# A change to a kernel

A Trainium2 kernel in Tile. Each change is traced through the code before it is run; then its result is given, and at the end why.

## The inputs

From the reference program:

~~~python
kernel_name = 'mk_xattn_ffn_d1_seqx_r4_61b588'
~~~

The reference program's inputs, by name, type and shape:

~~~text
x: float32 [4, 1024, 256]
ctx_1024: float32 [4, 77, 256]
fside_Bx16_0: float32 [4, 16]
L0_xattn_ln1_w: float32 [256]
L0_xattn_ln1_b: float32 [256]
L0_xattn_ln2_w: float32 [256]
L0_xattn_ln2_b: float32 [256]
L0_xattn_Wq: float32 [256, 1024]
L0_xattn_Wkv: float32 [256, 2048]
L0_xattn_Wout: float32 [1024, 256]
L0_ffn_Wr: float32 [256, 9]
L0_ffn_Wg: float32 [9, 256, 704]
L0_ffn_Wu: float32 [9, 256, 704]
L0_ffn_Wd: float32 [9, 704, 256]
~~~

## The kernel

This version passes the check below. Parts that the changes do not touch are left out, as marked.

~~~python
from contextlib import ExitStack
import concourse.bass as bass
import concourse.tile as tile
from concourse import mybir
from concourse.masks import make_identity
from concourse._compat import with_exitstack
F32 = mybir.dt.float32
I32 = mybir.dt.int32
U32 = mybir.dt.uint32
AF = mybir.ActivationFunctionType
ALU = mybir.AluOpType
AX = mybir.AxisListType
P = 128
EPS = 1e-5
NOWHERE = 1 << 20
@with_exitstack
def kernel_body(
    ctx: ExitStack,
    tc: tile.TileContext,
    x: bass.AP,
    ctx_in: bass.AP,
    fside: bass.AP,
# ... lines 23 to 34 left out
):
    nc = tc.nc
    B, N, D = x.shape
    J = ctx_in.shape[1]
    H = fside.shape[1]
    INNER = wq.shape[1]
    DH = INNER // H
    E, _, FF = wg.shape
    C = D // P
    NP = H // 2
    TOK = B * N
    TB = 512
    NS = TB // P
    NG = TOK // TB
    GPB = N // TB
    NF = FF // P
    FT = FF - NF * P
    HJ = H * J
    JA = 64
    JR = J - JA
    NR = 2
    HR = H // NR
    KC = NP + NR
    W = 16
    N2 = NP // 2
    NA = KC * P
    KT = KC + C
    Q = 32
    NQ = P // Q
    N_SUB = NG * NS
    LAG = 3
    DE = D + E
    HB = TB // J
    banks = [(h, min(HB, H - h)) for h in range(0, H, HB)]
    assert banks[-1][1] * J + E <= TB
    assert N2 == 4
    assert FT == 64 and DH == 64 and C == 2 and JR <= W and H * W == NR * P and B * W == JA
    ATT_SCALE = DH**-0.5
    V = P // 4
    QMAX = (2 * TOK + E * (V - 1)) // V
    QMIN = 2 * TOK // V
    NPAIR, EARLY, QUADS, ONES, FLEX, QUART = 26, 6, 6, 7, 5, 2
    PAIRS = NPAIR - EARLY - 2 * QUADS
    PARTS = {"early": 1, "quad": 1, "quad2": 1, "pair": 1, "one": 1, "flex": 2, "quart": 4}
    assert QMAX == 8 * NPAIR + 4 * (ONES + FLEX + QUART)
    assert QMIN - 7 * E > 8 * (NPAIR - 2) and QMIN - 8 * (NPAIR - 1) > 6 * E
    assert NPAIR - EARLY - E > 2 * (QUADS - 1)
    assert QMIN - 8 * NPAIR - 3 * E > 4 * (ONES - 2) and 2 * FLEX >= E + 1 and 4 * QUART >= E - 1
    LP = TOK + 3 * P
    WORDS = 4
    ROWS = E * LP + (ONES + 1) * P
    assert ROWS % P == 0 and LP % 2 == 0
    G_EARLY = NG - 4
    assert E * (2 * P - 1) + 2 * P * (EARLY - 1) < 2 * G_EARLY * TB
    x_v = x.flatten_outer_dims().rearrange("(g p s) d -> g p s d", p=P, s=NS)
    out_r = out.flatten_outer_dims()
    out_v = out_r.rearrange("(g p s) d -> g p s d", p=P, s=NS)
    ctx.enter_context(tc.manual_schedule())
    const = ctx.enter_context(tc.tile_pool(name="const", bufs=1))
    dram = ctx.enter_context(tc.tile_pool(name="dram", bufs=1, space=bass.MemoryType.DRAM))
    y_d = dram.tile([TOK, D], F32, name="y_d")
    u_d = dram.tile([P, NP * DE], F32, name="u_d")
    a_d = [dram.tile([P, KT * P], F32, name=f"a_d{i}") for i in range(2)]
    list_d = dram.tile([ROWS, WORDS], I32, name="list_d")
    ident = const.tile([P, P], F32, name="ident")
    make_identity(nc, ident)
    eps_t = const.tile([P, 1], F32, name="eps_t")
    nc.vector.memset(eps_t, EPS)
    ones = const.tile([P, P], F32, name="ones")
    nc.vector.memset(ones, 1.0)
    seen = const.tile([P, E], F32, name="seen")
    nc.vector.memset(seen, 0.0)
    tab = ctx.enter_context(tc.tile_pool(name="tab", bufs=1))
    ps_mm = ctx.enter_context(tc.tile_pool(name="ps_mm", bufs=5, space=bass.MemoryType.PSUM))
    ps_sc = ctx.enter_context(tc.tile_pool(name="ps_sc", bufs=1, space=bass.MemoryType.PSUM))
    assert len(banks) == 3
    stat = ctx.enter_context(tc.tile_pool(name="stat", bufs=4))
    halves = [ExitStack() for _ in range(2)]
    ctx.enter_context(halves[1])
    attention = ctx.enter_context(ExitStack())
    BH = B // 2
    def strips(out, left, right, **kw):
        for a in range(0, P, Q):
            nc.tensor.matmul(out[a : a + Q], left(a), right, **kw)
    def mm_tile(name):
        return ps_mm.tile([P, TB], F32, tag="mm", name=name)
    turn_of = [0]
    def bank_tile(name):
        turn_of[0] = (turn_of[0] + 1) % 8
        if turn_of[0] < 5:
            return mm_tile(name)
        k = turn_of[0] - 5
        return ps_sc.tile([P, TB], F32, tag=f"sc{k}", name=name)
    def evict(k, dst, src):
        if k % 2:
            nc.vector.tensor_copy(dst, src)
        else:
            nc.scalar.copy(dst, src)
    g_half, u_half = {}, {}
    for i in (1, 0):
        apool = halves[i].enter_context(tc.tile_pool(name=f"apool{i}", bufs=1))
        g_half[i] = apool.tile([P, BH, C, HJ + E], F32, name=f"g{i}")
        u_half[i] = apool.tile([P, BH, KC, DE], F32, name=f"u{i}")
    g_sb = [g_half[b // BH][:, b % BH] for b in range(B)]
    u_sb = [u_half[b // BH][:, b % BH] for b in range(B)]
    WARM = 6
    idle = u_half[0][:, 0, 0, :D]
    nc.vector.memset(idle, 0.0)
    def warm(ks):
        for k in ks:
            nc.tensor.matmul(
                bank_tile(f"warm{k}")[:, :D], idle[:, :P], idle, start=True, stop=True
            )
    warm(range(2 * WARM // 3))
    rank = const.tile([P, NS, E], F32, name="rank")
    base = const.tile([P, NS, E], F32, name="base")
# ... lines 151 to 153 left out
    def moments(src, n, name):
        k = src.shape[1]
        st = stat.tile([P, k, 6], F32, tag="bn", name=f"bn_{name}")
        mv = stat.tile([P, k, 2], F32, tag="mv", name=f"mv_{name}")
        for i in range(k):
            nc.vector.bn_stats(st[:n, i, :], src[:n, i, :])
        for i in range(k):
            nc.vector.bn_aggr(mv[:n, i, :], st[:n, i, :])
        return mv
    pools = {}
    zs, an_of, lines = [], [], []
    def open_attention():
        for name, bufs in (("qpool", 2), ("rpool", 2)):
            pools[name] = attention.enter_context(tc.tile_pool(name=name, bufs=bufs, side="right"))
        q = pools["qpool"]
        zs.extend(q.tile([P, D], F32, name=f"z{i}", bufs=1) for i in range(2))
        an_of.append(q.tile([P, KT * P], F32, name="an", bufs=1))
        for z in zs + [an_of[0][:, NA:]]:
            nc.gpsimd.memset(z[:, D - 1 : D], 1.0)
        for i in range(3):
            lines.append(
                [q.tile([P, NS, WORDS], F32, name=f"line{i}_{k}", bufs=1) for k in range(2)]
            )
            for t in lines[-1]:
                nc.gpsimd.memset(t.bitcast(I32), NOWHERE)
        for an in an_of:
            nc.gpsimd.memset(an[:, H * JA : NA], 0.0)
    xg = {}
    pools["xpool"] = attention.enter_context(tc.tile_pool(name="xpool", bufs=4, side="right"))
    def load_x(g):
        xg[g] = pools["xpool"].tile([P, NS, D], F32, tag="x", name=f"x{g}")
        nc.sync.dma_start(out=xg[g], in_=x_v[g])
    zscale, zstats = {}, {}
    def query_stats(g, s):
        if g not in zstats:
            zstats[g] = stat.tile([P, NS, 6], F32, tag="bnq", name=f"bn_q{g}", bufs=2)
        return nc.vector.bn_stats(zstats[g][:, s, :], xg[g][:, s, :])
    def query_variance(g):
        st = zstats.pop(g)
        mv = stat.tile([P, NS, 2], F32, tag="mvq", name=f"mv_q{g}", bufs=3)
        for s in range(NS):
            nc.vector.bn_aggr(mv[:, s, :], st[:, s, :])
        var = stat.tile([P, NS], F32, tag="qvar", name=f"qvar{g}")
        nc.vector.tensor_scalar(var, mv[:, :, 1], 1.0 + EPS, EPS * EPS, ALU.mult, ALU.add)
        zscale[g] = [mv, var]
    def query_root(g):
        sd = stat.tile([P, NS], F32, tag="qsd", name=f"qsd{g}")
        nc.scalar.activation(sd, zscale[g][1], AF.Sqrt)
        zscale[g].append(sd)
    def off_mean(name, g, mv, r):
        o = stat.tile([P, NS], F32, tag=name, name=f"{name}{g}")
        nc.vector.scalar_tensor_tensor(o, mv[:, :, 0], -1.0, r, ALU.mult, ALU.mult)
        return o
    def query_scale(g):
        mv, _, sd = zscale[g]
        r = stat.tile([P, NS], F32, tag="qr", name=f"qr{g}")
        nc.vector.reciprocal(r, sd)
        zscale[g] = (off_mean("qo", g, mv, r), r, sd)
    zTs, exs, sms, lgs, aTs, nmx, fstats, pscs = {}, {}, {}, {}, {}, {}, {}, {}
    def query(i):
        g, s = divmod(i, NS)
        o, r, _ = zscale[g]
        z = zs[i % 2] if i < LAG else an_of[0][:, NA:]
        nc.scalar.activation(
            z[:, : D - 1], xg[g][:, s, : D - 1], AF.Identity,
            bias=o[:, s : s + 1], scale=r[:, s : s + 1],
        )
    def query_turn(i):
        z = zs[i % 2]
        pz = mm_tile(f"pz{i}")
        for c in range(C):
            nc.tensor.transpose(pz[:, c * P : (c + 1) * P], z[:, c * P : (c + 1) * P], ident)
        zT = zTs[i] = pools["qpool"].tile([P, C, P], F32, tag="zT", name=f"zT{i}")
        nc.scalar.copy(zT.rearrange("p c t -> p (c t)"), pz[:, : C * P])
    def turned_query(i, c):
        if i < LAG:
            return lambda a: zTs[i][:, c, a : a + Q]
        return lambda a: aTs[i - LAG][:, a // Q, KC + c, :]
    def scores(i, k):
        h, n = banks[k]
        if k == 0:
            nmx[i] = stat.tile([P, H], F32, tag="mx", name=f"mx{i}")
        psc = pscs[k] = ps_sc.tile([P, TB], F32, tag=f"sc{k}", name=f"psc{i}_{k}")
        w = n * J + (E if h + n == H else 0)
        for c in range(C):
            strips(
                psc[:, :w], turned_query(i, c), g_sb[i // NS // GPB][:, c, h * J : h * J + w],
                start=(c == 0), stop=(c == C - 1),
            )
        nc.vector.tensor_reduce(
            nmx[i][:, h : h + n], psc[:, : n * J].rearrange("p (h j) -> p h j", h=n), AX.X,
            ALU.max, negate=True,
        )
    def exponentials(i, k):
        h, n = banks[k]
        if k == 0:
            exs[i] = pools["qpool"].tile([P, H, J], F32, tag="ex", name=f"ex{i}")
            sms[i] = stat.tile([P, H], F32, tag="sm", name=f"sm{i}")
        for q in range(n):
            nc.scalar.activation(
                exs[i][:, h + q, :], pscs[k][:, q * J : (q + 1) * J], AF.Exp,
                bias=nmx[i][:, h + q : h + q + 1], accum_out=sms[i][:, h + q : h + q + 1],
            )
    def queries_logits(i):
        g, s = divmod(i, NS)
        if s == 0:
            lgs[g] = pools["rpool"].tile([P, NS, E], F32, tag="lg", name=f"lg{g}")
        n = banks[-1][1] * J
        nc.scalar.activation(
            lgs[g][:, s, :], pscs[len(banks) - 1][:, n : n + E], AF.Copy,
            scale=zscale[g][2][:, s : s + 1],
        )
    def attention_weights(i):
        ex, sm = exs.pop(i), sms.pop(i)
        rs = stat.tile([P, H], F32, tag="rs", name=f"rs{i}")
        nc.vector.reciprocal(rs, sm)
        an = an_of[0]
        nc.vector.tensor_tensor(
            an[:, : H * JA].rearrange("p (h j) -> p h j", h=H), ex[:, :, 0:JA],
            rs.unsqueeze(2).to_broadcast([P, H, JA]), ALU.mult,
        )
        four = H // N2
        nc.vector.tensor_tensor(
            an[:, H * JA : NA].rearrange("p (m w n) -> p n m w", w=W, n=N2)[:, :, :, :JR],
            ex[:, :, JA:J].rearrange("p (n m) j -> p n m j", n=N2),
            rs.rearrange("p (n m) -> p n m", n=N2).unsqueeze(3).to_broadcast([P, N2, four, JR]),
            ALU.mult,
        )
    def weights_turn(i):
        turned = pools["qpool"].tile([P, NQ, KT, Q], F32, tag="anT", name=f"anT{i}", bufs=1)
        nc.vector.transpose(turned, an_of[0].rearrange("p (k q t) -> p q k t", q=NQ, t=Q))
        nc.sync.dma_start(out=a_d[i % 2], in_=turned.rearrange("p q k t -> p (q k t)"))
    def weights_back(i):
        aT = aTs[i] = pools["qpool"].tile([P, NQ, KT, Q], F32, tag="aT", name=f"aT{i}")
        there = a_d[i % 2]
        by_key = there.rearrange("(a i) (q m) -> q i a m", i=Q, q=NQ)
        for q in range(NQ):
            nc.sync.dma_start(
                out=aT[q * Q : (q + 1) * Q].rearrange("i a k t -> i a (k t)"), in_=by_key[q]
            )
    pos = {}
    def values(i):
        b = i // NS // GPB
        aT = aTs.pop(i)
        po = pos[i] = mm_tile(f"po{i}")
        for n in range(KC):
            strips(
                po[:, :DE], lambda a: aT[:, a // Q, n, :], u_sb[b][:, n, :],
                start=(n == 0), stop=(n == KC - 1),
            )
    def attended(i):
        g, s = divmod(i, NS)
        po = pos.pop(i)
        nc.vector.tensor_tensor(xg[g][:, s, :], po[:, :D], xg[g][:, s, :], ALU.add)
        nc.vector.tensor_tensor(lgs[g][:, s, :], po[:, D:DE], lgs[g][:, s, :], ALU.add)
    def residual_stats(i):
        g, s = divmod(i, NS)
        if s == 0:
            fstats[g] = stat.tile([P, NS, 6], F32, tag="bnf", name=f"bn_f{g}", bufs=2)
        nc.vector.bn_stats(fstats[g][:, s, :], xg[g][:, s, :])
    vsides = ExitStack()
    vside = vsides.enter_context(tc.tile_pool(name="vside", bufs=1))
    with ExitStack() as kvs:
        kside = kvs.enter_context(tc.tile_pool(name="kside", bufs=1))
        crows = kside.tile([2, D], F32, name="crows")
        frows = kside.tile([2, B, NP], F32, name="frows")
# ... lines 320 to 322 left out
        junk = const.tile([P, 1], F32, name="junk")
        nc.scalar.activation(junk, eps_t, AF.Sqrt)
        wrow = kside.tile([P, D], F32, name="wrow")
        wq_sb = kside.tile([P, C, INNER], F32, name="wq_sb")
        wk_sb = kside.tile([P, C, INNER], F32, name="wk_sb")
        QT = 4
        brow = vside.tile([P, NP // QT, B * J], F32, name="brow")
        wv_sb = vside.tile([P, C, INNER], F32, name="wv_sb")
        wo_sb = vside.tile([P, NP, DE], F32, name="wo_sb")
        assert B == NS
        cx, cn = (pools["xpool"].tile([P, B, D], F32, tag="x", name=n) for n in ("cx", "cn"))
# ... lines 334 to 347 left out
        nrow = kside.tile([1, D], F32, name="nrow")
        nc.gpsimd.dma_start(out=nrow, in_=ln2_w.rearrange("(o d) -> o d", o=1))
        qb = kside.tile([P, C, P // QT], F32, name="qb")
        nc.gpsimd.memset(qb, 0.0)
        nc.gpsimd.dma_start(out=qb[:, :, 0], in_=ln2_b.rearrange("(c p) -> p c", p=P))
        wr_sb = vside.tile([P, C, E], F32, name="wr_sb")
        wr_last = vside.tile([P, E], F32, name="wr_last")
        nc.gpsimd.dma_start(out=wr_sb, in_=wr.rearrange("(c p) e -> p c e", p=P))
        nc.gpsimd.dma_start(out=wr_last, in_=wr[D - 1 : D, :].to_broadcast([P, E]))
        cst = kside.tile([P, B, 6], F32, name="cst")
        cmv = kside.tile([P, B, 2], F32, name="cmv")
# ... lines 359 to 362 left out
        csd = kside.tile([P, B], F32, name="csd")
        cr = kside.tile([P, B], F32, name="cr")
        cm = kside.tile([P, B], F32, name="cm")
        nc.scalar.activation(csd[:J], cmv[:J, :, 1], AF.Sqrt, bias=eps_t[:J])
        wqT = kside.tile([P, NP, D], F32, name="wqT")
        cT = vside.tile([P, C, B * J], F32, name="cT")
        cwb = kside.tile([P, C, 2], F32, name="cwb")
        warm(range(2 * WARM // 3, WARM))
        two = kside.tile([2, 2, P // 2], F32, name="two")
        nc.vector.tensor_copy(two, ident[:2, :2].unsqueeze(2).to_broadcast([2, 2, P // 2]))
        def turn_queries(k):
            pt = bank_tile(f"pwq{k}")
            for n in range(2):
                for c in range(C):
                    nc.tensor.transpose(
                        pt[:, n * D + c * P : n * D + (c + 1) * P],
                        wq_sb[:, c, (2 * k + n) * P : (2 * k + n + 1) * P], ident,
                    )
            return pt
        wlast = kside.tile([P, NP], F32, name="wlast")
        def scale_queries(k, pt):
            two = slice(2 * k, 2 * k + 2)
            nc.vector.tensor_tensor(
                wqT[:, two, :], pt.rearrange("p (n d) -> p n d", n=2),
                wrow.unsqueeze(1).to_broadcast([P, 2, D]), ALU.mult,
            )
            nc.vector.tensor_scalar(wlast[:, two], wqT[:, two, D - 1], -1.0, None, ALU.mult)
        def take_last(k):
            for n in (2 * k, 2 * k + 1):
                nc.scalar.activation(
                    wqT[:, n, :], wqT[:, n, :], AF.Identity, bias=wlast[:, n : n + 1]
                )
# ... lines 395 to 432 left out
        shift = kside.tile([P, NP, B], F32, name="shift")
        scale1 = kside.tile([P, NP, B], F32, name="scale1")
        def rows_to_all():
            pfs, pw = bank_tile("pfs"), bank_tile("pw")
            nc.tensor.matmul(
                pfs[:, : B * NP], two.rearrange("r t p -> r (t p)"),
                frows.rearrange("r b n -> r (b n)"), start=True, stop=True,
            )
            nc.tensor.matmul(pw[:, :D], ones[:1, :], nrow, start=True, stop=True)
            nc.scalar.copy(wrow, pw[:, :D])
            heads = pfs[:, : B * NP].rearrange("p (b n) -> p n b", b=B)
            nc.vector.tensor_scalar(scale1, heads, ATT_SCALE, ATT_SCALE, ALU.mult, ALU.add)
            nc.vector.tensor_scalar(shift, heads, ATT_SCALE, None, ALU.mult)
        warm(range(WARM, WARM + 1))
        cfold_all = kside.tile([P, NP, P // QT], F32, name="cfold")
        nc.vector.memset(cfold_all, 0.0)
        cfold = cfold_all[:, :, : 2 * B].rearrange("p n (t b) -> p n t b", t=2)
        def place_of(n, t):
            k, q = divmod(n, N2)
            return (2 * q + t) * 2 + k
        crow = kside.tile([P, D], F32, name="crow")
        cq = kside.tile([P, NP], F32, name="cq")
        def small_offsets():
            pcq = bank_tile("pcq")
            for c in range(C):
                for q in range(QT):
                    nc.tensor.matmul(
                        pcq[q * P // QT : (q + 1) * P // QT, :D], qb[:, c, :],
                        wq_sb[:, c, q * quarter : (q + 1) * quarter],
                        start=(c == 0), stop=(c == C - 1),
                    )
            return pcq
        TURN = NP - NP // 2
        kT = kside.tile([P, NP, B * J], F32, name="kT")
        kTs = kside.tile([P, NP, B * J], F32, name="kTs")
# ... lines 468 to 499 left out
        def turn_offsets():
            pt = bank_tile("pcqt")
            for k in range(2):
                nc.tensor.transpose(
                    pt[:, k * P : (k + 1) * P], crow[:, k * P : (k + 1) * P], ident
                )
            return pt
        def take_offsets(pt):
            nc.vector.tensor_copy(
                cq.rearrange("p (q k) -> p q k", k=2),
                pt[:, : 2 * P].rearrange("p (k q r) -> p q k r", k=2, q=QT)[:, :, :, 0],
            )
        def fold_offsets():
            for t in range(2):
                half = slice(64 * t, 64 * t + 64)
                nc.vector.tensor_tensor(
                    cfold[half, :, t, :], scale1[half],
                    cq[half].unsqueeze(2).to_broadcast([64, NP, B]), ALU.mult,
                )
                nc.vector.tensor_tensor(
                    cfold[half, :, t, :], cfold[half, :, t, :], shift[half], ALU.add
                )
        wz = vside.tile([P, C, E], F32, name="wz")
        WC = 32
        wc_all = vside.tile([P, C, WC], F32, name="wc")
        nc.vector.memset(wc_all, 0.0)
        wc = wc_all[:, :, :E]
        mean = vside.tile([P, E], F32, name="mean")
        def router_mean():
            pm = bank_tile("pm")
            for c in range(C):
                nc.tensor.matmul(
                    pm[:, :E], ones, wr_sb[:, c, :], start=(c == 0), stop=(c == C - 1)
                )
            return pm
        def router_weights(pm):
            nc.vector.tensor_tensor(
                wz, wr_sb, wr_last.unsqueeze(1).to_broadcast([P, C, E]), ALU.subtract
            )
            nc.vector.tensor_scalar(mean, pm[:, :E], 1.0 / D, None, ALU.mult)
            nc.vector.tensor_tensor(
                wc, wr_sb, mean.unsqueeze(1).to_broadcast([P, C, E]), ALU.subtract
            )
        vals = vside.tile([P, NP, B, JA], F32, name="vals")
        vrem = vside.tile([P, NP, B, W], F32, name="vrem")
        urem = vside.tile([P, NP, DE], F32, name="urem")
        first = nc.gpsimd.memset(vrem, 0.0)
        tc.add_manual_dep(
# ... lines 548 to 551 left out
        before = const.tile([P, P], F32, name="before")
# ... lines 553 to 556 left out
        tok_i = const.tile([P, NS], I32, name="tok_i")
        nc.gpsimd.iota(tok_i, pattern=[[1, NS]], base=0, channel_multiplier=NS)
        def wide_iota(name, pattern, shape):
            i = vside.tile(shape, I32, name=f"{name}_i")
            nc.gpsimd.iota(i, pattern=pattern, base=0, channel_multiplier=0)
            return i, tab.tile(shape, F32, name=name)
        MOST = max(EARLY, QUADS, PAIRS, ONES, 2 * FLEX, 4 * QUART)
        num_i, num = wide_iota("num", [[1, MOST], [0, E]], [P, MOST, E])
        lane_i = tab.tile([P, 1], I32, name="lane_i")
        nc.gpsimd.iota(lane_i, pattern=[[0, 1]], base=0, channel_multiplier=1)
        lane, lane2, lane4, thirds = (
            tab.tile([P, 1], F32, name=n) for n in ("lane", "lane2", "lane4", "thirds")
        )
        past_lane = tab.tile([P, 5], F32, name="past_lane")
        lanes_of = {1: lane, 2: lane2, 4: lane4}
        part = {n: tab.tile([P, n], F32, name=f"part{n}") for n in (2, 4)}
# ... lines 573 to 585 left out
        PAD = 8
        sums = {}
        for name in ("early", "first", "quad", "pair", "one", "flex", "quart"):
            sums[name] = [tab.tile([P, PAD + E], F32, name=f"{name}_sum{k}") for k in range(5)]
            for t in sums[name]:
                nc.gpsimd.memset(t[:, :PAD], 0.0)
        fill = kside.tile([P, ROWS * WORDS // P], I32, name="fill")
# ... lines 593 to 628 left out
        def offset_rows(b, queues):
            nc.vector.tensor_copy(g_sb[b][:, :, HJ:], wz)
            for t in range(2):
                for k in range(NP // QT):
                    queues[t].dma_start(
                        out=g_sb[b][P - 1 : P, C - 1, :HJ].rearrange(
                            "p (q t k j) -> p q t k j", q=QT, t=2, j=J
                        )[:, :, t, k, :],
                        in_=brow.rearrange("(q r) k m -> q r k m", q=QT)[
                            :, t * B + b, k, b * J : (b + 1) * J
                        ],
                    )
        offset_rows(0, (nc.sync, nc.gpsimd))
        wopool = kvs.enter_context(tc.tile_pool(name="wopool", bufs=1))
        woT = wopool.tile([P, C, INNER], F32, name="woT")
        wl = wopool.tile([P, INNER // 4], F32, name="wl")
        def turn_wo(k, c):
            pt = bank_tile(f"pwo{k}_{c}")
            for q in range(TB // P):
                nc.tensor.transpose(
                    pt[:, q * P : (q + 1) * P], wo_sb[:, k + q, c * P : (c + 1) * P], ident
                )
            evict(c, woT[:, c, k * P : k * P + TB], pt)
        def wo_logits():
            pl = mm_tile("pwl")
            for c in range(C):
                for i in range(4):
                    nc.tensor.matmul(
                        pl[i * WC : (i + 1) * WC, :quarter], wc_all[:, c, :],
                        woT[:, c, i * quarter : (i + 1) * quarter],
                        start=(c == 0), stop=(c == C - 1),
                    )
            nc.vector.tensor_copy(wl, pl[:, :quarter])
        def turn_logits():
            pt = mm_tile("pwlt")
            for q in range(2):
                nc.tensor.transpose(
                    pt[:, q * P : (q + 1) * P], wl[:, q * P : (q + 1) * P], ident
                )
            nc.vector.tensor_copy(
                wo_sb[:, :, D:].rearrange("p (i q) e -> p i q e", i=4),
                pt[:, : 2 * P].rearrange("p (q i e) -> p i q e", q=2, i=4)[:, :, :, :E],
            )
        def context_values(k, new=mm_tile):
            n = k // 2 + k % 2 * N2
            pv = new(f"pv{n}")
            for c in range(C):
                w, kw = wv_sb[:, c, n * P : (n + 1) * P], dict(start=(c == 0), stop=(c == C - 1))
                if k < 2:
                    nc.tensor.matmul(pv[:, : B * J], w, cT[:, c, :], **kw)
                else:
                    strips(pv[:, : B * J], lambda a: w[:, a : a + Q], cT[:, c, :], **kw)
            src = pv[:, : B * J].rearrange("p (b j) -> p b j", b=B)
            evict(k, vals[:, n], src[:, :, 0:JA])
            evict(k, vrem[:, n, :, :JR], src[:, :, JA:J])
        def quarters_of(n, name, left, new):
            pus = [new(f"{name}_{t}") for t in range(2)]
            for k in range(2):
                for t, pu in enumerate(pus):
                    half = slice(64 * t, 64 * t + 64)
                    nc.tensor.matmul(
                        pu[64 * k : 64 * k + 64, :DE], left(n + k * N2)[half],
                        wo_sb[half, n + k * N2, :], start=True, stop=True,
                    )
            return pus
        def first_keys(b, n, new):
            pus = quarters_of(n, f"pu{b}_{n}", lambda m: vals[:, m, b, :], new)
            for t, pu in enumerate(pus):
                evict(t, u_sb[b][:, 2 * n + t, :], pu[:, :DE])
        def other_keys(n):
            pus = quarters_of(
                n, f"pur{n}", lambda m: vrem[:, m].rearrange("p b w -> p (b w)"), mm_tile
            )
            for t, pu in enumerate(pus):
                evict(t, urem[:, 2 * n + t, :], pu[:, :DE])
        def other_keys_there():
            nc.sync.dma_start(out=u_d, in_=urem.rearrange("p n d -> p (n d)"))
        def other_keys_placed(b):
            rows = u_d.rearrange("(k b w) (n m) -> k b (w n) m", b=B, w=W, n=N2)
            for k in range(2):
                nc.sync.dma_start(
                    out=u_sb[b][64 * k : 64 * k + 64, NP:, :],
                    in_=rows[k, b].rearrange("p (t d) -> p t d", t=2),
                )
        def fill(*what, new=mm_tile):
            for b, n in what:
                first_keys(b, n, new)
        def first_scores(k):
            scores(0, k)
            exponentials(0, k)
# ... lines 719 to 748 left out
    def rest_of_keys(*ns, last=False):
        for n in ns:
            other_keys(n)
        if last:
            other_keys_there()
# ... lines 754 to 762 left out
    END = max(left)[0]
    left[END, 2] = numbers
    def extra(i, k):
        left.get((i, k), lambda: None)()
    sent = []
    def after(i, others, reason):
        for other in others:
            tc.add_manual_dep(
                i.ins, other.ins.name,
                mybir.DependencyInfo(mybir.DependencyClass.Sync, mybir.DependencyReason.DATA),
                reason=reason,
            )
    PRODUCT = "product"
    wide = [P, NS, E]
    routed = {}
    def small(g, name, shape=(P, NS), dt=F32, **kw):
        return pools["rpool"].tile(list(shape), dt, tag=f"r_{name}", name=f"r_{name}{g}", **kw)
    def over(t):
        return t.unsqueeze(2).to_broadcast(wide)
    later = []
    def residual(g):
        def kept():
            nc.sync.dma_start(out=out_v[g], in_=xg[g])
        if g == NG - 2:
            later.append(kept)
        else:
            kept()
        mv = stat.tile([P, NS, 2], F32, tag="mvf", name=f"mv_f{g}", bufs=2)
        st = fstats.pop(g)
        for s in range(NS):
            yield nc.vector.bn_aggr(mv[:, s, :], st[:, s, :])
        routed[g] = dict(mv=mv)
    def root(g):
        sd = routed[g]["sd"] = small(g, "sd")
        nc.scalar.activation(sd, routed[g]["mv"][:, :, 1], AF.Sqrt, bias=eps_t)
    def logits(g):
        v = nc.vector
        r = routed[g]["r"] = small(g, "r")
        yield v.reciprocal(r, routed[g]["sd"])
        lg = lgs.pop(g)
        yield v.tensor_tensor(lg, lg, over(r), ALU.mult)
        mx, pb = small(g, "mx"), small(g, "pb", wide)
        routed[g]["pb"] = pb
        yield v.tensor_reduce(mx, lg, AX.X, ALU.max)
        yield v.tensor_tensor(pb, lg, over(mx), ALU.subtract)
    def exponential(g):
        nc.scalar.activation(routed[g]["pb"], routed[g]["pb"], AF.Exp)
    def normalised(g):
        y = pools["rpool"].tile([P, NS, D], F32, tag="y", name=f"y{g}", bufs=1)
        r = routed[g]["r"]
        o = off_mean("fo", g, routed[g]["mv"], r)
        for s in range(NS):
            yield nc.scalar.activation(
                y[:, s, :], xg[g][:, s, :], AF.Identity,
                bias=o[:, s : s + 1], scale=r[:, s : s + 1],
            )
        nc.sync.dma_start(out=y_d.rearrange("(g p s) d -> g p s d", p=P, s=NS)[g], in_=y)
    def choices(g):
# ... lines 821 to 846 left out
        tg = small(g, "tg", (P, NS), I32)
        nc.gpsimd.tensor_scalar(tg, tok_i, g * TB, None, ALU.add)
        entries = []
        for k in range(2):
            entry = lines[g % 3][k]
            entries.append(entry)
            nc.gpsimd.tensor_copy(
                entry.bitcast(I32)[:, :, 0 : 3 + k : 2 + k], tg.unsqueeze(2).to_broadcast([P, NS, 2])
            )
            yield v.tensor_tensor(entry[:, :, 1], m[k], rb, ALU.mult)
        routed[g].update(o=o, sel=sel, cums=cums, entries=entries)
    def ranks(g):
        pp = routed[g]["pp"] = mm_tile(f"pp{g}")
        sel, cums = routed[g]["sel"], routed[g]["cums"]
        for k, (w, what) in enumerate(((before, sel), (ones, cums))):
            strips(
                pp[:, : NS * E], lambda a: w[:, a : a + Q], what.rearrange("p s e -> p (s e)"),
                start=(k == 0), stop=(k == 1),
            )
    def places(g):
# ... lines 867 to 872 left out
        for k in range(2):
# ... lines 874 to 876 left out
            yield v.tensor_copy(place_i, place)
            for s in range(NS):
                pending.append((place_i, entries[k], s))
                if g < G_EARLY:
                    scatter()
    pending = []
    def scatter(behind=None):
        if not pending:
            return
        place_i, entry, s = pending.pop(0)
        i = nc.gpsimd.indirect_dma_start(
            out=list_d[:, :],
            out_offset=bass.IndirectOffsetOnAxis(ap=place_i[:, s : s + 1], axis=0),
            in_=entry.bitcast(I32)[:, s, :], in_offset=None,
            bounds_check=E * LP - 1, oob_is_err=False,
        )
        if behind is not None:
            after(i, [behind], "the lists' places go out one by one")
        apart(i, sent, "other places of the lists")
        apart(i, early_got, "an early block's places are those of earlier groups")
        sent.append(i)
    early_got = []
    def apart(i, others, reason):
        for other in others:
            tc.declare_no_dep(i.ins, other.ins, reason=reason)
    def row(name):
        return tab.tile([P, E], F32, name=name)
    def count_of(name):
        yield PRODUCT
        pc = mm_tile(f"pc_{name}")
        nc.tensor.matmul(pc[:, :E], ones, seen, start=True, stop=True)
        count = tabs[f"{name}_count"] = row(f"{name}_count")
        yield nc.vector.tensor_copy(count, pc[:, :E])
    tabs = {}
    NEAREST = 1.5 * 2**23
    def whole(dst, src, n, up=False):
        frac = (n - 1) / (2 * n)
        yield nc.vector.tensor_scalar(dst, src, 1 / n, frac if up else -frac, ALU.mult, ALU.add)
        yield nc.vector.tensor_scalar(dst, dst, NEAREST, -NEAREST, ALU.add, ALU.add)
    def summed(name, src):
        cur = sums[name][0]
        yield nc.vector.tensor_copy(cur[:, PAD:], src)
        for k in range(4):
            nxt = sums[name][k + 1]
            yield nc.vector.tensor_tensor(
                nxt[:, PAD:], cur[:, PAD:], cur[:, PAD - (1 << k) : PAD + E - (1 << k)], ALU.add
            )
            cur = nxt
        tabs[f"{name}_ends"] = cur[:, PAD:]
    def place(name, src, n, step, size, begin=None):
        v = nc.vector
        yield from summed(name, src)
        past = tab.tile([P, n, E], F32, name=f"{name}_past")
# ... lines 930 to 933 left out
        ef = tab.tile([P, n], F32, name=f"{name}_ef")
        yield v.tensor_reduce(ef, past, AX.X, ALU.add)
        ei = tab.tile([P, n], I32, name=f"{name}_ei")
# ... lines 937 to 939 left out
        yield v.tensor_scalar(weight, src, -float(step), float(size), ALU.mult, ALU.add)
        if begin is not None:
            yield v.tensor_tensor(weight, weight, begin, ALU.subtract)
            yield v.tensor_tensor(
# ... lines 944 to 946 left out
        at = tab.tile([P, n], F32, name=f"{name}_at")
# ... lines 948 to 955 left out
        if parts > 1:
            split_at = at.rearrange("p (m h) -> p m h", h=parts)
            n //= parts
            at = tab.tile([P, n], F32, name=f"{name}_both")
# ... lines 960 to 964 left out
        ai = tab.tile([P, n], I32, name=f"{name}_ai")
        yield v.tensor_copy(ai, at)
        tabs[name] = (ei, ai)
        if name == "quad":
            second = tab.tile([P, n], I32, name="quad2_ai")
# ... lines 970 to 972 left out
    def within(name, src, n, out):
        v = nc.vector
        yield v.tensor_tensor(out, src, tabs[f"{name}_ends"], ALU.subtract)
        yield v.tensor_scalar(out, out, float(n), 0.0, ALU.add, ALU.max)
        yield v.tensor_tensor(out, out, src, ALU.min)
    taken = row("taken")
    def early_blocks():
        yield from count_of("early")
        full = row("full")
        yield from whole(full, tabs["early_count"], 2 * P)
        yield from place("early", full, EARLY, P, LP // 2)
        yield from within("early", full, EARLY, taken)
    PLACES = "places"
    def late_blocks():
# ... lines 987 to 990 left out
        total = tab.tile([P, 1], F32, name="total")
# ... lines 992 to 1036 left out
    LEAD = 2
    LEAD_Y = LEAD + 1
    NB_W, NB_Y = LEAD + 2, LEAD_Y + 1
    TS = 2 * P
    FA = 4 * P
    FB = FF - FA
    SETS = 3
    KINDS = {"Q": ("quad", "quad2"), "P": ("pair",), "O": ("one",), "F": ("flex",), "X": ("quart",)}
    made = {k: 0 for k in PARTS}
    blocks = [(2, i, "early") for i in range(EARLY)]
    uppers, turn_set = {}, 0
    order = "QO PF PO QX PO QF PF PO QX PO QF PF"
    for step in order.replace(" ", ""):
        for kind in KINDS[step]:
            uppers[len(blocks)] = [(turn_set + k) % SETS for k in range(PARTS[kind] - 1)]
            turn_set += PARTS[kind] - 1
            blocks.append((2 if step in "QP" else 1, made[kind], kind))
            made[kind] += 1
    for nh, kind in ((2, "quad"), (1, "one"), (2, "quad2"), (1, "one"), (2, "pair")):
        blocks.append((nh, made[kind], kind))
        made[kind] += 1
    assert list(made.values()) == [0, QUADS, QUADS, PAIRS, ONES, FLEX, QUART]
    NBLK = len(blocks)
    LAST = NBLK - 1
# ... lines 1061 to 1071 left out
    def of(tiles, j):
        return tiles[j % len(tiles)]
    def open_late():
        attention.close()
        pool = ctx.enter_context(tc.tile_pool(name="late", bufs=1, side="right"))
        for n in range(SETS):
            for key, shape in (("w", [P, C, 2 * FF]), ("d", [P, NF + 1, D])):
                late[key, n] = pool.tile(shape, F32, name=f"{key}_up{n}")
            nc.gpsimd.memset(late["d", n][0:64, NF, :], 0.0)
    def open_experts():
        for name, bufs in (("wpool", LEAD + 1), ("fpool", 1), ("spool", 2)):
            pools[name] = ctx.enter_context(tc.tile_pool(name=name, bufs=bufs))
        f = pools["fpool"]
        hids.extend(f.tile([P, NF + 1, TS], F32, name=f"hid{i}") for i in range(2))
        wds.extend(f.tile([P, NF + 1, D], F32, name=f"wd{i}") for i in range(NB_W))
        yins.extend(f.tile([P, 2, D], F32, name=f"yin{i}") for i in range(NB_Y))
        ids.extend(f.tile([P, b[0], WORDS], I32, name=f"ids{j}") for j, b in enumerate(blocks))
        for t in hids + wds:
            nc.gpsimd.memset(t[0:64, NF, :], 0.0)
        for t in yins:
            nc.gpsimd.memset(t, 0.0)
    partly = []
    quads, next_down = {}, [0]
    def weights(j, in_parts=False):
# ... lines 1096 to 1101 left out
        else:
            w = pools["wpool"].tile([P, C, 2 * FF], F32, tag="wgu", name=f"wgu{j}")
# ... lines 1104 to 1116 left out
    def weights_upper(k):
        def begin(j):
            _, i, kind = blocks[j]
            sets = uppers.get(j, ()) if j < LAST else ()
            if k <= len(sets):
                at = PARTS[kind] * i + len(sets) - k + 1
                n = sets[-k]
                advance(load(tabs[kind][0][0:1, at : at + 1], late["w", n], late["d", n]))
        return begin
# ... lines 1126 to 1143 left out
    def gather(dst, src, offsets, bound=None):
        kw = {} if bound is None else dict(bounds_check=bound - 1, oob_is_err=False)
        return nc.gpsimd.indirect_dma_start(
            out=dst, out_offset=None, in_=src,
            in_offset=bass.IndirectOffsetOnAxis(ap=offsets, axis=0), **kw,
        )
    def tokens(j):
        nh, i, kind = blocks[j]
        while j == EARLY and pending:
            scatter()
        got = gather(
            ids[j].rearrange("p h t -> p (h t)"), lists[nh], tabs[kind][1][:, i : i + 1]
        )
        if j in (0, EARLY):
            after(got, sent, "all places of the lists")
        if j < EARLY:
            apart(got, sent[2 * NS * G_EARLY :], "an early block's places are those of earlier groups")
            early_got.append(got)
    def inputs(j):
        for h in range(blocks[j][0]):
            bound = TOK if j >= EARLY else G_EARLY * TB
            gather(of(yins, j)[:, h, :], y_d[:bound, :], ids[j][:, h, 0:1], bound)
    def turned_tile(j):
        xT = xTs[j] = pools["spool"].tile([P, C, TS], F32, tag="xT", name=f"xT{j}")
        return xT
    def turning(j):
        nh, xT = blocks[j][0], turned_tile(j)
        for a in range(0, P, Q):
            for q in range(0, P, Q):
                yield nc.vector.transpose(
                    xT[q : q + Q].rearrange("p c (h t) -> p h c t", t=P)[:, :nh, :, a : a + Q],
                    of(yins, j)[a : a + Q].rearrange("p h (c d) -> p h c d", d=P)[
                        :, :nh, :, q : q + Q
                    ],
                )
    def turn(j):
        nh, xT = blocks[j][0], turned_tile(j)
        px = ps_sc.tile([P, TB], F32, tag="sc0", name=f"px{j}").rearrange("p (c t) -> p c t", c=C)
        for c in range(C):
            for h in range(nh):
                nc.tensor.transpose(
                    px[:, c, h * P : (h + 1) * P], of(yins, j)[:, h, c * P : (c + 1) * P], ident
                )
        nc.scalar.copy(xT[:, :, : nh * P], px[:, :, : nh * P])
    UP = [FF + FB + f * P for f in range(FA // P)] + [FF + FT + f * P for f in range(NF - FA // P)]
    def hidden_pair(j, also={}, upcoming=iter(())):
        (w,), xT, hid = wgus.pop(j), xTs.pop(j), hids[j % 2]
        for f in range(NF + 1):
# ... lines 1192 to 1198 left out
            sl = pools["spool"].tile([P, TS], F32, tag="sl", name=f"sl{j}_{f}")
            if f < NF:
                nc.scalar.activation(sl, pg[:, 0, :], AF.Silu)
                made = nc.vector.tensor_tensor(hid[:, f, :], pg[:, 1, :], sl, ALU.mult)
                for _ in range((0, 4)[f > 0] if not j else 2 if j > 1 else 0):
                    scatter(made)
            else:
                nc.scalar.activation(sl[64:128, :], pg[0:64, 0, :], AF.Silu)
# ... lines 1207 to 1213 left out
    def hidden_thin(j, upcoming=iter(())):
        (w,), xT, hid = wgus.pop(j), xTs.pop(j), of(hids, j)
        for f in range(0, NF + 1, 2):
# ... lines 1217 to 1225 left out
            sl = pools["spool"].tile([P, TS], F32, tag="sl", name=f"sl{j}_{f}").rearrange(
# ... lines 1227 to 1239 left out
    def lanes(of_experts):
        n = P // len(of_experts)
        return [slice(h * n, (h + 1) * n) for h in range(len(of_experts))]
    def hidden_one(j, upcoming=iter(())):
        ws, xT = wgus.pop(j), xTs.pop(j)
        hs = hss[j] = pools["spool"].tile([P, NF + 1, P], F32, tag="hs", name=f"hs{j}", bufs=1)
# ... lines 1246 to 1258 left out
        for to, gate, up, n in ((FA, 0, FB + FT, FB - FT), (FF, FB - FT, FB, FT)):
# ... lines 1260 to 1263 left out
    def hidden_turn(j):
        hs, hid = hss.pop(j), of(hids, j)
        for a in range(0, P, Q):
            for q in range(0, P, Q):
                n = NF + (q >= P - FT)
                nc.vector.transpose(hid[q : q + Q, :n, a : a + Q], hs[a : a + Q, :n, q : q + Q])
    def down(j):
        ds, hid, nh = downs.pop(j), of(hids, j), blocks[j][0]
        co = cos[j] = pools["spool"].tile([P, 2, D], F32, tag="co", name=f"co{j}", bufs=3)
# ... lines 1273 to 1283 left out
    def down_tile(j, h):
        po_next[0] = 3 - po_next[0]
        return ps_sc.tile([P, TB], F32, tag=f"sc{po_next[0]}", name=f"po{j}_{h}")
    def rounds_of(j):
        return [(j, 0)] if PARTS[blocks[j][2]] == 1 else [(j, 2), (j, 3)]
    def adding(j, word):
        sent = []
        for h in range(blocks[j][0]):
            i = nc.gpsimd.indirect_dma_start(
                out=out_r, out_offset=bass.IndirectOffsetOnAxis(ap=ids[j][:, h, word : word + 1], axis=0),
                in_=cos[j][:, h, :], in_offset=None, bounds_check=TOK - 1, oob_is_err=False,
                compute_op=ALU.add,
            )
            for other in sent:
                tc.declare_no_dep(i.ins, other.ins, reason="other rows of the output")
            sent.append(i)
    STEP, HOLD = 12, 3
    rest, held = [], [0]
    def pump():
# ... lines 1303 to 1305 left out
        for _ in range(STEP if rest else 0):
            got = next(rest[0], None)
            if got is None:
                rest.pop(0)
                if not rest:
                    fetch()
                return
# ... lines 1313 to 1315 left out
            if got is PLACES:
                while pending:
                    scatter()
                return
    UPPER = [(f"upper{k}", weights_upper(k), LEAD + k) for k in range(1, SETS + 1)]
    ahead = {n: 0 for n in ("weights", "inputs", "tokens", *(n for n, _, _ in UPPER))}
    def fetch(in_parts=False):
# ... lines 1323 to 1327 left out
        ):
            if name == "inputs":
                while ahead["tokens"] < min(now[0] + lead_y + 1, end):
                    tokens(ahead["tokens"])
                    ahead["tokens"] += 1
            while ahead[name] < min(now[0] + lead + 1, end):
                fn(ahead[name], in_parts) if name == "weights" else fn(ahead[name])
                ahead[name] += 1
    now = [0]
    po_next = [2]
    def known():
        return NBLK if "quart" in tabs else EARLY + 2 if "quad2" in tabs else EARLY
    def advance(what, n=None):
        for _ in range(n) if n is not None else iter(int, 1):
            if next(what, None) is None:
                return True
        return False
    def routing(g):
        yield from residual(g)
        root(g)
        yield from logits(g)
        exponential(g)
        yield from normalised(g)
        yield from choices(g)
        yield from listed(g)
    def listed(g):
        yield PRODUCT
        ranks(g)
        yield from places(g)
    chosen, early = None, None
    for i in range(N_SUB + 1):
        g, s = divmod(i, NS)
        now_on = i < N_SUB
        d = i - LAG
        gr, sr = divmod(i - LAG + 1, NS)
        q = gr - 1
        if now_on:
            if i:
                scores(i, 0)
                exponentials(i, 0)
                extra(i, 0)
            if 0 < i < LAG - 1:
                query_turn(i + 1)
        if i > 0:
            attention_weights(i - 1)
        if now_on and i:
            scores(i, 1)
            exponentials(i, 1)
            extra(i, 1)
        if i > 0:
            weights_turn(i - 1)
        if 1 < i < 2 + B:
            other_keys_placed(i - 2)
        if i >= N_SUB - 1:
            weights_back(i - 1)
        for fn in later if not now_on else ():
            fn()
        if gr >= 0 and sr == 1 and q > 0:
            ranks(q - 1)
        if now_on:
            if i:
                scores(i, 2)
                exponentials(i, 2)
                queries_logits(i)
            for j in (2, LAG) if not i else (i + LAG,) if i + LAG < N_SUB else ():
                query(j)
            if i:
                extra(i, 2)
            if i == END:
# ... lines 1397 to 1399 left out
        if d > 0:
            residual_stats(d - 1)
        if i - LAG + 1 == (G_EARLY + 1) * NS + 2:
            early = early_blocks()
            advance(early, 2)
        if d >= 0:
            values(d)
        if s == 0 and 0 < g and g + 1 < NG:
            query_scale(g + 1)
        if s == 1 and g + 2 < NG:
            load_x(g + 2)
        if s == 3 and g + 2 < NG:
            for k in range(NS):
                query_stats(g + 2, k)
        if gr >= 0 and sr == 0 and q > 0:
            advance(chosen)
        if gr >= 0 and sr == 1:
            if g + 2 < NG:
                query_variance(g + 2)
# ... lines 1419 to 1424 left out
            if q > 0:
                advance(places(q - 1))
        if gr >= 0 and sr == 2 and q >= 0:
            advance(logits(q))
            exponential(q)
            advance(normalised(q))
        if early is not None:
            if advance(early, 3 if sr == 3 else 9):
                early = None
                now[0] = -1
                fetch(in_parts=True)
        elif partly and i < N_SUB - 1 and advance(partly[0], 1):
            partly.pop(0)
        if 0 < i < N_SUB - 1:
            weights_back(i - 1)
        if gr >= 0 and sr == 3 and q >= 0:
            chosen = choices(q)
            advance(chosen, 14)
        if d >= 0:
            attended(d)
        if i == BH * GPB * NS + LAG - 1:
            halves[0].close()
            open_experts()
    for parts in partly:
        advance(parts)
    def listed_second_last():
        yield from choices(NG - 2)
        yield from listed(NG - 2)
    def late_values(i):
        residual_stats(i - 1)
        values(i)
        attended(i)
    def last_values():
        late_values(N_SUB - 1)
        residual_stats(N_SUB - 1)
        rest.append(routing(NG - 1))
        rest.append(late_blocks())
    rest.append(listed_second_last())
    in_first = {0: [lambda: late_values(N_SUB - 2)], 3: [last_values], 4: [lambda: turn(1)]}
    delayed = []
    for j in range(LAST):
        now[0] = j
        if j == EARLY:
            assert not rest
            open_late()
        fetch()
        upcoming = turning(j + 1) if j >= EARLY else iter(())
        if blocks[j][0] == 2:
            hidden_pair(j, {} if j else in_first, upcoming)
        elif blocks[j][2] == "one":
            hidden_thin(j, upcoming)
        else:
            hidden_one(j, upcoming)
        if 0 < j < EARLY:
            turn(j + 1)
        advance(upcoming)
# ... lines 1481 to 1486 left out
        if j in hss:
            hidden_turn(j)
    assert not delayed
    hidden_pair(LAST, {1: [lambda: down(LAST - 1), lambda: adding(*rounds_of(LAST - 1)[0])]})
    down(LAST)
    adding(*rounds_of(LAST)[0])
_INS = [
# ... lines 1494 to 1498 left out
_OUTS = [((4, 1024, 256), "float32")]
def kernel(**inputs):
# ... lines 1501 to 1507 left out
    for name in _INS:
        a = _np.ascontiguousarray(inputs[name])
        arrays[f"in_{name}_dram"] = a
        args.append(nc.dram_tensor(f"in_{name}_dram", a.shape, _mybir.dt.from_np(a.dtype), kind="ExternalInput").ap())
    for i, (shape, dtype) in enumerate(_OUTS):
        dt = _mybir.dt.from_np(_np.dtype(dtype))
        args.append(nc.dram_tensor(f"out_{i}_dram", shape, dt, kind="ExternalOutput").ap())
    with _tile.TileContext(nc) as tc:
        kernel_body(tc, *args)
    r = _run(nc, [arrays], core_ids=[0])
    got = tuple(r.results[0][f"out_{i}_dram"] for i in range(len(_OUTS)))
    return got[0]
~~~

## The check

Each version is built for the chip and then run in the instruction-level simulator with its race detector on. The run must end, and the outputs must be finite and agree with the reference within bounds. A version can fail by a data race, a semaphore race, a deadlock, NaN or inf, wrong values, a read of memory that it has not written, or a refusal by the build. The simulator fills memory that was never written with NaN and refuses most reads of bytes that still belong to an earlier tile. Tile gives a tile its slot at its first write; tiles of one tag take their slots in the order in which the code first writes them, while other ready work may be reordered; a deadlock over slots is found when the kernel is built. The race detector takes semaphore waits and drains, with what follows from them, as order. Queue order serves between TensorE's matmuls and transposes, except in the row-tile case below; on another engine it does not order a compute instruction's write after an earlier compute instruction's read, whatever the distance. It also counts as data races, when nothing orders them, two engines on one PSUM bank and 32-partition quadrant, reads included; two matmuls from different row tiles of one tiling mode into one bank and quadrant; and two Pool instructions in which different Q7 cores both read or both write the same 16 partitions, the cores being counted from each operand's start partition. A wait on an engine's compute instruction covers its earlier compute instructions. Most reads of SBUF or PSUM bytes last written under another tensor's name are refused, padding included.

## Change 1, to the kernel above

~~~diff
--- before.py
+++ after.py
@@ -63,6 +63,7 @@
     NQ = P // Q
     N_SUB = NG * NS
     LAG = 3
+    RIDE = LAG + 2
     DE = D + E
     HB = TB // J
     banks = [(h, min(HB, H - h)) for h in range(0, H, HB)]
@@ -213,7 +214,7 @@
     def query(i):
         g, s = divmod(i, NS)
         o, r, _ = zscale[g]
-        z = zs[i % 2] if i < LAG else an_of[0][:, NA:]
+        z = zs[i % 2] if i < RIDE else an_of[0][:, NA:]
         nc.scalar.activation(
             z[:, : D - 1], xg[g][:, s, : D - 1], AF.Identity,
             bias=o[:, s : s + 1], scale=r[:, s : s + 1],
@@ -226,7 +227,7 @@
         zT = zTs[i] = pools["qpool"].tile([P, C, P], F32, tag="zT", name=f"zT{i}")
         nc.scalar.copy(zT.rearrange("p c t -> p (c t)"), pz[:, : C * P])
     def turned_query(i, c):
-        if i < LAG:
+        if i < RIDE:
             return lambda a: zTs[i][:, c, a : a + Q]
         return lambda a: aTs[i - LAG][:, a // Q, KC + c, :]
     def scores(i, k):
@@ -240,7 +241,7 @@
                 psc[:, :w], turned_query(i, c), g_sb[i // NS // GPB][:, c, h * J : h * J + w],
                 start=(c == 0), stop=(c == C - 1),
             )
-        nc.vector.tensor_reduce(
+        return nc.vector.tensor_reduce(
             nmx[i][:, h : h + n], psc[:, : n * J].rearrange("p (h j) -> p h j", h=n), AX.X,
             ALU.max, negate=True,
         )
@@ -281,8 +282,9 @@
         )
     def weights_turn(i):
         turned = pools["qpool"].tile([P, NQ, KT, Q], F32, tag="anT", name=f"anT{i}", bufs=1)
-        nc.vector.transpose(turned, an_of[0].rearrange("p (k q t) -> p q k t", q=NQ, t=Q))
+        made = nc.vector.transpose(turned, an_of[0].rearrange("p (k q t) -> p q k t", q=NQ, t=Q))
         nc.sync.dma_start(out=a_d[i % 2], in_=turned.rearrange("p q k t -> p (q k t)"))
+        return made
     def weights_back(i):
         aT = aTs[i] = pools["qpool"].tile([P, NQ, KT, Q], F32, tag="aT", name=f"aT{i}")
         there = a_d[i % 2]
@@ -877,8 +879,6 @@
             yield v.tensor_copy(place_i, place)
             for s in range(NS):
                 pending.append((place_i, entries[k], s))
-                if g < G_EARLY:
-                    scatter()
     pending = []
     def scatter(behind=None):
         if not pending:
@@ -1149,7 +1149,7 @@
         )
     def tokens(j):
         nh, i, kind = blocks[j]
-        while j == EARLY and pending:
+        while pending and (j == EARLY or len(sent) < 2 * NS * G_EARLY):
             scatter()
         got = gather(
             ids[j].rearrange("p h t -> p (h t)"), lists[nh], tabs[kind][1][:, i : i + 1]
@@ -1366,16 +1366,18 @@
                 scores(i, 0)
                 exponentials(i, 0)
                 extra(i, 0)
-            if 0 < i < LAG - 1:
+            if 0 < i < RIDE - 1:
                 query_turn(i + 1)
         if i > 0:
             attention_weights(i - 1)
         if now_on and i:
-            scores(i, 1)
+            scatter(scores(i, 1))
             exponentials(i, 1)
             extra(i, 1)
         if i > 0:
-            weights_turn(i - 1)
+            turned = weights_turn(i - 1)
+            if now_on:
+                scatter(turned)
         if 1 < i < 2 + B:
             other_keys_placed(i - 2)
         if i >= N_SUB - 1:
@@ -1389,8 +1391,10 @@
                 scores(i, 2)
                 exponentials(i, 2)
                 queries_logits(i)
-            for j in (2, LAG) if not i else (i + LAG,) if i + LAG < N_SUB else ():
-                query(j)
+            if i + 2 < RIDE:
+                query(i + 2)
+            if RIDE <= i + LAG < N_SUB:
+                query(i + LAG)
             if i:
                 extra(i, 2)
             if i == END:
~~~

### Trace

**Step 1. The hunks.**
- H1: new constant `RIDE = LAG + 2 = 5`.
- H2 `query`: queries 0..4 go to `zs[i % 2]`; from 5 on to `an_of[0][:, NA:]`.
- H3 `turned_query`: scores 0..4 read `zTs[i]` (tag `zT`, 2 slots); from 5 on they read `aTs[i - 3]`.
- H4, H5: `scores` returns its `tensor_reduce`, `weights_turn` its `transpose`.
- H6 `places`: the immediate `scatter()` for `g < G_EARLY` is removed.
- H7 `tokens`: drains `pending` while `j == EARLY` or `len(sent) < 2 * NS * G_EARLY`.
- H8: `query_turn(i + 1)` for i = 1..3 (tag `mm`, `zT`).
- H9: from trip 1 on, two `scatter(behind)` calls per trip with `now_on`, writing `list_d`, reading `place_i` and `lines`.
- H10: new schedule of `query`.

Constants: TOK = 4096, TB = 512, NS = 4, NG = 8, N_SUB = 32, G_EARLY = 4, so 32 early scatters.

**Step 2. Query schedule (H2, H8, H10).** Queries 0 and 1, their first turns and `first_scores` have no printed call; the prologue lines are left out. The loop by hand:
- i=0: `query(2)` into zs[0].
- i=1: `query_turn(2)` reads zs[0]; `query(3)` into zs[1].
- i=2: `query_turn(3)` reads zs[1]; `query(4)` into zs[0]; `query(5)` into `an`.
- i=3: `query_turn(4)` reads zs[0]; `query(6)` into `an`.
- i=28: `query(31)`, the last.

Is a `zs` tile overwritten before its turn? zs[0] is read at trip 1 and rewritten at the end of trip 2. zs[1] held query 1; `scores(1, 0)` needs `zTs[1]` at the top of trip 1, so its turn is traced earlier than `query(3)`. Tile tracks these write-after-read pairs. Is `zscale[1]` ready for `query(4)`? It moves from trip 1 to trip 2, later than before. The ones column is set by `memset(z[:, D - 1 : D], 1.0)` for both tiles. Each query 2..31 is made once.

**Step 3. `zT` slots.** zT2 is first written in trip 1 after `scores(1, 0)`, in the slot of zT0. zT3, in trip 2, needs the slot of zT1, last read by `scores(1, 2)` in trip 1. zT4, in trip 3, needs that of zT2, last read in trip 2. Two are live at most, and each release lies earlier in program order, so no slot cycle forms. `pz` takes one `mm` tile, read at once by `nc.scalar.copy`; `po0` at trip 3 is freed by `attended(0)`. Five slots hold them.

**Step 4. The ride through `an` (H3).** `scores(5)` reads `aTs[2]`. `query(5)` is written at the end of trip 2, `weights_turn(2)` transposes `an` in trip 3, `weights_back(2)` follows at the end of trip 3, and `values(2)` pops `aTs[2]` in trip 5 after `scores(5, 2)`. The offset of 3 matches. Trip 31 reads `aTs[28]`, carrying `query(31)` from trip 28.

**Step 5. What the first two turns read.** `weights_turn` reads all of the tile: `an_of[0].rearrange("p (k q t) -> p q k t", ...)` spans `KT * P` columns, including `[NA : NA + 256]`. Writers of that tail under the name `an`:
- `memset(z[:, D - 1 : D], 1.0)`: column NA+255 only.
- `memset(an[:, H * JA : NA], 0.0)`: stops at NA.
- `attention_weights`: `[: H * JA]` and `[H * JA : NA]`.
- `query(i)` with `i >= RIDE`: columns NA..NA+254.

Before the change `query(LAG)` at trip 0 wrote those 255 columns ahead of `weights_turn(0)` at trip 1. After it, the first such write is `query(5)` at the end of trip 2. Could a left-out line write them? The prologue's calls of `query` use small indices, which go to `zs`; the old loop itself issued queries 2 and 3. On the printed lines, `weights_turn(0)` in trip 1 and `weights_turn(1)` in trip 2 read columns NA..NA+254 on all 128 partitions before anything has written them as `an`.

**Step 6. How that read ends.** Two cases: bytes never touched hold NaN, bytes of an earlier tensor still belong to it; for this transpose the check refuses a read of either. If NaN were carried, it would go `anT0` → `a_d[0]` → `aT0[:, :, KC:, :]`. `values(0)` reads `for n in range(KC)` only, and `scores(3)`, `scores(4)` now read `zTs`, so it would reach no arithmetic and no output.

Which case holds depends on where `an` lies. `qpool` opens in `open_attention`, whose call is in left-out lines. The printed allocations bound it. `u_half` and `g_half` take, per partition, with NP = 8 (N2 = 4), H = 16, KC = 10, E = 16 (four doubling steps in `summed`), HB = 6 and so J between 74 and 80: u is 2·2·10·272·4 = 43,520 bytes, g about 2·2·2·1250·4 = 40,000. `xpool` is 4·4096 = 16,384. `kside` holds `wq_sb`, `wk_sb`, `wqT` at 8,192 each, `kT` and `kTs` near 10,000 each, and `fill` at (16·4480 + 1024)·4/128·4 = 9,088; `vside` adds roughly 40,000; `wopool` 9,216. That is near 195 KiB of the 208 KiB usable that the Trainium skill's "SBUF — State Buffer" gives. `qpool` needs `an`, `anT` and two `aT` at 6,144 each, two `ex` near 5,000, plus `z` and `zT`: about 39 KiB. It cannot sit wholly in untouched space, so most of it overlays bytes of the closed prologue pools. The tail of `an` then most likely still holds another tensor's bytes, and the check refuses such a read.

**Step 7. Delayed scatters (H6, H9).** `places(q - 1)` runs when `sr == 1`, at i = 4·gr + 3 with g = gr − 2: trips 11, 15, 19, 23, 27, 31 for g = 0..5. Each adds 8 to `pending`; the next four trips issue two each, unless `tokens` drains them sooner. Group 0 goes out in trips 12–15, and both of trip 15's scatters precede `places(1)`. Is `lines[g % 3]` rewritten too soon? `choices(3)` starts at trip 21, six trips after group 0 has left. `place_i` is allocated in left-out lines of `places`; for g = 0..5 its readers are all traced before the next group's tiles are written. `pending` is empty in trips 1–11, where `scatter` returns at once. `after` adds a vector-to-Pool edge pointing back in program order.

**Step 8. Early blocks (H7).** `early_blocks` starts at i − 2 = 22, i = 24. Group 3 is appended at trip 23, after 24 sends. Whenever `tokens(0)` is first called, the loop fills `sent` to at least 32 before `after(got, sent, ...)`. Group 4 goes out in trips 28–31 with `apart(i, early_got, ...)`, into places claimed to be disjoint; `tokens` declares the mirror case with `sent[32:]`. Disjointness rests on the left-out lines of `place`. Group 4 has left `pending` by the loop's end, so `hidden_pair` has fewer to send, and `j == EARLY` drains the rest. A race on `list_d` is possible here, but only from trip 28.

**Step 9. Weighing.** The build should accept the change: no new tile, no slot cycle. The read of the unwritten tail of `an` in `weights_turn(0)` happens on every schedule, in trip 1, before any scatter. The space estimate speaks against those bytes being virgin. The forecast is a refused read of unwritten or foreign memory at the first `nc.vector.transpose` of `an`.

Verdict before the run: it reads memory that it has not written, or goes out of bounds (chance of passing: 17 in 100).

### Result

The version read memory that it had not written, or went out of bounds.

~~~text
RuntimeError: Attempt to read data for sbuf tensor an_600 (id: 112) accessed memory that's potentially conflicting with
  - cfold_223 (line 449, id: 45)
  - crow_225 (line 455, id: 46)
~~~

## Trying a fix

Step 5 found this fault: `an_600` (id 112) holds `cfold_223` (id 45) and `crow_225` (id 46) bytes where nothing wrote its tail. A repair must write columns NA to NA+254 before `weights_turn(0)`; extending the existing `memset` keeps the new query ride and the ones column.

~~~diff
--- before.py
+++ after.py
@@ -179,5 +179,5 @@
                 nc.gpsimd.memset(t.bitcast(I32), NOWHERE)
         for an in an_of:
-            nc.gpsimd.memset(an[:, H * JA : NA], 0.0)
+            nc.gpsimd.memset(an[:, H * JA : KT * P - 1], 0.0)
     xg = {}
     pools["xpool"] = attention.enter_context(tc.tile_pool(name="xpool", bufs=4, side="right"))
~~~

The wider `memset` ends at column NA+254, beside the ones column, so the first two transposes read only bytes written as `an`. No tile or space is added, and Tile orders the write before them and before `query(5)`. The risk left is what the refused read hid: the delayed scatters, above all group 4 in trips 28 to 31 beside the early gathers, whose dependencies rest partly on left-out lines. A pass is the likelier outcome. Chance of passing: 72 in 100.

The patched version passed the check.

The run confirms that writing the tail of `an` removes the refused read, and no race that the forecast feared was reported; the patched version was not run on a chip. The patch gives up no part of the change, but by the code it only quiets the check: the values that it writes reach no arithmetic and no output. "A repair must write columns NA to NA+254" is too strong: first turns that leave these columns out would also avoid the read. The forecast rested partly on left-out lines.

## Why change 1 failed

The check refuses most reads of bytes last written under another tensor's name, this `nc.vector.transpose`'s included, even where the values go unused. In the passing kernel `query(LAG)` in trip 0 protected the whole-tile `nc.vector.transpose`. The change made `query(5)` in trip 2 the first write of columns NA to NA+254, traced after `weights_turn(0)` and `weights_turn(1)` have read them. By the code only the checker objects: `values` skips these chunks, and `turned_query` reads them only from `aTs[2]` on. Chip: not run.

The trace in hindsight. Step 5 decided it; the message settles step 6's doubt.

Step 6 is false in "E = 16": the assert `QMAX == 8 * NPAIR + 4 * (ONES + FLEX + QUART)` = 264 gives E = 9. So u is 2·2·10·265·4 = 42,400 bytes, not "43,520", and `fill` is (9·4480 + 1024)·4/128·4 = 5,168, not "9,088". "HB = 6" is right: `ctx_1024` gives J = 77, and `TB // J` = 512 // 77 = 6.

Step 7's "the next four trips issue two each" fails for group 5: it is appended in trip 31, and trip 32, without `now_on`, issues none. Step 9's "no new tile" is false: `query_turn(3)` and `query_turn(4)` add `pz` and `zT` tiles under existing tags.

Step 8's possible race on `list_d` was not reported for the patched version, which keeps the same scatter lines.

Steps 2, 5, 6, 7 and 8 rested partly on left-out lines (prologue, `places`, `place`).

To carry over. When a change delays the first producer of one part of a tile that is read whole (a full-tile transpose or DMA), list for the first trips who has written each column range under that tile's name, including columns that nothing downstream uses.
